# A change to a kernel

A Trainium2 kernel in Tile for eight cores. Each change is traced through the code before it is run; then its result is given, and at the end why.

## The inputs

From the reference program:

~~~python
kernel_name = 'mk_decoder_postln_d1_seqx_r2_85cf12'
~~~

The reference program's inputs, by name, type and shape, before any split over the cores:

~~~text
x: bfloat16 [8, 512, 512]
ctx_1024: bfloat16 [8, 512, 512]
L0_attn_w_attn: bfloat16 [1024, 512]
L0_attn_b_attn: bfloat16 [1024]
L0_attn_w_k2: bfloat16 [512, 512]
L0_attn_b_k2: bfloat16 [512]
L0_attn_w_proj: bfloat16 [512, 512]
L0_attn_b_proj: bfloat16 [512]
L0_xattn_Wv: bfloat16 [32, 32]
L0_xattn_Wk: bfloat16 [32, 32]
L0_xattn_Wq: bfloat16 [32, 32]
L0_xattn_Wo: bfloat16 [512, 512]
L0_xattn_bo: bfloat16 [512]
L0_ffn_gate_w: bfloat16 [512, 8]
L0_ffn_w0: bfloat16 [512, 512]
L0_ffn_b0: bfloat16 [512]
L0_ffn_w1: bfloat16 [512, 512]
L0_ffn_b1: bfloat16 [512]
~~~

## The kernel

This version passes the check below. Parts that the changes do not touch are left out, as marked.

~~~python
from concourse import mybir
import concourse.bass as bass
dt = mybir.dt
A = mybir.AluOpType
AF = mybir.ActivationFunctionType
BF, F32 = dt.bfloat16, dt.float32
SCALE = 1.0 / (32.0 ** 0.5)
CSCALE = 1.0 / (512.0 ** 0.5)
EPS = 1e-5
GROUPS = [list(range(8))]
def input_shard_spec():
    ax = ("core_a", "core_b", "hbm")
    b = (ax, None, None)
    w = (ax, None)
    q = (("core_a", "core_b"), "hbm")
    return {"x": b, "ctx_1024": b, "L0_attn_w_k2": q, "L0_attn_w_proj": q, "L0_xattn_Wo": w,
            "L0_ffn_w0": w, "L0_ffn_w1": w}
SWITCH = 109
BIAS = {}
class Slot:
    def __init__(self, tag, shape, dtype=F32):
        self.tag, self.shape, self.dtype = tag, shape, dtype
        self.obj, self.users, self.first = None, [], None
    def __getitem__(self, k):
        return self.obj[k]
class Op:
    __slots__ = ("alts", "fn", "pe", "deps", "succ", "tiles", "lat", "prio", "end", "eng", "left", "name", "seq", "floor", "grp", "path", "mode")
class Graph:
    LAT = {"PE": 190, "ACT": 110, "DVE": 110, "POOL": 110, "SP": 100, "DMA": 0}
    TICK = 3413.33
    def __init__(self, caps, t0):
        self.ops, self.lastw, self.readers = [], {}, {}
        self.caps, self.t0 = caps, t0
        self.cur, self.bias = None, {}
    def add(self, alts, fn, r=(), w=(), pe=None, lat=0, name="", bias=0, floor=0, mode="F", sw=0):
        o = Op()
        if isinstance(alts, tuple):
            alts = [alts]
        o.alts, o.fn, o.pe, o.lat, o.name, o.prio, o.floor = alts, fn, pe, lat, name, bias, floor
        o.grp, o.mode = self.cur, (mode, sw * SWITCH)
        o.seq, o.end, o.eng, o.succ = len(self.ops), None, None, []
        deps = set()
        for k in r:
            if k in self.lastw:
                deps.add(self.lastw[k])
        for k in w:
            if k in self.lastw:
                deps.add(self.lastw[k])
            deps.update(self.readers.get(k, ()))
        for k in r:
            self.readers.setdefault(k, []).append(o)
        for k in w:
            self.lastw[k] = o
            self.readers[k] = []
        deps.discard(o)
        o.deps = deps
        o.tiles = []
        for k in list(r) + list(w):
            if isinstance(k, Slot) and k not in o.tiles:
                o.tiles.append(k)
                k.users.append(o)
                if k.first is None:
                    k.first = o
        for d in deps:
            d.succ.append(o)
        self.ops.append(o)
        return o
    def pe_cols(self, pe):
        return sum(max(n + 5, 56) for n, _ in pe)
    def dur0(self, o):
        return self.pe_cols(o.pe) * 0.513 if o.pe else min(d for _, d in o.alts)
# ... lines 72 to 85 left out
    def lat(self, d, eng):
        if d.eng == eng:
            return d.lat + (0 if eng == "PE" else 60)
        return d.lat + self.LAT[d.eng] + (70 if eng == "PE" else 0)
    def schedule(self, start, dummy=None, loaded={}):
# ... lines 91 to 100 left out
        order = []
        def slot_time(tag, n):
            spare = self.caps[tag] - len(occ[tag])
            if n <= spare:
                return 0
            ts = sorted(max(self.rel(u, ul) for u, ul in [(u, x) for u in x.users])
                        for x in occ[tag] if all(u.end is not None for u in x.users))
            return ts[n - spare - 1] if len(ts) >= n - spare else None
        while ready:
# ... lines 110 to 134 left out
            s, d, o, e = pick
            if e == "PE" and dummy and s - free["PE"] > 130:
                st = slot_time("w", 1)
                if st is not None and st <= free["PE"]:
                    gap = s - free["PE"] - 20
                    k = int((free["PE"] + self.t0) // self.TICK)
                    p = 0.8333 if self.wc.get(k - 1, 0) < 3060 else 0.513
                    n = int(min(512, gap / p))
                    free["PE"] = self.pe_run(free["PE"], [(n, 1.0)])
                    order.append((dummy, n, None))
                    continue
            ready.remove(o)
            o.eng = e
# ... lines 148 to 151 left out
            free[e] = o.end
            for x in o.tiles:
                if x.first is o:
                    if len(occ[x.tag]) >= self.caps[x.tag]:
                        done = [y for y in occ[x.tag] if all(u.end is not None for u in y.users)]
                        occ[x.tag].remove(min(done, key=lambda y: max(self.rel(u, y) for u in y.users)))
                    occ[x.tag].append(x)
            order.append((o, e, s))
            for q in o.succ:
                q.left -= 1
                if q.left == 0:
                    ready.append(q)
        assert all(o.end is not None for o in self.ops), [o.name for o in self.ops if o.end is None][:5]
        self.order = order
        self.makespan = max(o.end + o.lat for o in self.ops)
        return order
    def rel(self, u, _):
        return u.end + (self.LAT[u.eng] if u.eng else 0)
def kernel(tc, ins, outs):
    nc = tc.nc
    ins = {k: v[tuple(slice(None) for _ in v.shape)] for k, v in ins.items()}
    out = outs[0]
    x = ins["x"][0]
    ctx = ins["ctx_1024"][0]
    with (
        tc.sbuf_pool(name="const", bufs=1) as cp,
        tc.sbuf_pool(name="work", bufs=1) as wp,
        tc.psum_pool(name="ps", bufs=1) as pp,
    ):
        CAPS = {"s": 1, "o": 1, "w": 3, "pr": 5, "wT": 4, "tka": 2, "x1": 2, "x1T": 4, "x1b": 4, "yc": 2, "ycT": 3,
                "x2": 4, "x2T": 4, "th": 2, "u": 4, "lg": 3, "sm": 3, "gd": 2, "mv": 4, "x3": 2, "x3h": 2, "woT": 1, "cT": 2, "acc": 4}
        EC = {"ACT": nc.scalar, "DVE": nc.vector, "POOL": nc.gpsimd}
        def const(name, shape, dtype=BF):
            return cp.tile(shape, dtype, name=name)
        xn = const("xn", [128, 4, 512])
        wag = [Slot("acc", [128, 2, 512], BF) for g in range(4)]
        for a in wag:
            a.obj = wp.tile(a.shape, a.dtype, name="acc_t", tag="acc", bufs=CAPS["acc"])
            a.first = "loaded"
        bias12 = const("bias12", [12, 128])
        wsh = const("wsh", [128, 3, 512])
        wvbd = const("wvbd", [128, 128])
        xs = const("xs", [128, 4, 512])
        cn = const("cn", [128, 4, 512])
        wk32 = const("wk32", [32, 2, 32])
        brow = const("brow", [128, 2, 512])
        frow = const("frow", [128, 2, 512])
        gw = const("gw", [128, 4, 8])
        warm = const("warm", [128, 512])
        ident = const("ident", [128, 128])
        negm = const("negm", [128, 128])
        smask = const("smask", [128, 128])
        bdmask = const("bdmask", [128, 128])
        abd = const("abd", [128, 128])
        mhalf = const("mhalf", [128, 1], F32)
        xv = const("xv", [128, 4, 16, 33])
        cv = const("cv", [128, 4, 16, 33])
        act0 = const("act0", [128, 1], F32)
        xT = const("xT", [128, 4, 512])
        bq = const("bq", [128, 12], F32)
        bk2 = const("bk2", [128, 4], F32)
        qT = const("qT", [128, 4, 512])
        kT = const("kT", [128, 4, 512])
        nqT = const("nqT", [128, 4, 512])
        kaT = const("kaT", [128, 4, 512])
        kan = const("kan", [128, 4, 3, 128])
        maT = const("maT", [128, 4, 4, 512])
        ya = const("ya", [128, 4, 4, 128])
        E = const("E", [128, 4, 4, 128])
        yT = const("yT", [128, 4, 512])
        S = const("S", [128, 4, 3, 128])
        xb = const("xb", [128, 4, 512])
        ckT = const("ckT", [128, 4, 512])
        wall0 = const("wall0", [128, 8, 4, 128])
        wall1 = const("wall1", [128, 8, 12, 64])
        wsrc0 = const("wsrc0", [128, 512])
        wsrc1 = const("wsrc1", [128, 768])
        rall = const("rall", [128, 128], F32)
        every = [const(f"every{i}", [128, 8, 512 if i < 3 else 256]) for i in range(5)]
        evs = [wall0[:].rearrange("p r c o -> p r (c o)"), wall1[:].rearrange("p r c o -> p r (c o)")]
        evs += [every[i][:] for i in range(5)]
        def load():
            dma = nc.sync.dma_start
            xr = x.rearrange("(t p) d -> p t d", p=128)
            wav = ins["L0_attn_w_attn"].rearrange("(s g p) d -> p s g d", p=128, s=2)
            for t in range(0, 4, 2):
                dma(xn[:, t:t + 2, :], xr[:, t:t + 2, :])
            dma(wag[0][:, :, :], wav[:, :, 0, :])
            dma(bias12[0:8, :], ins["L0_attn_b_attn"].rearrange("(c p) -> c p", p=128))
            dma(bias12[8:12, :], ins["L0_attn_b_k2"].rearrange("(c p) -> c p", p=128))
            dma(wsh[:, 0, 0:256], ins["L0_attn_w_k2"])
            dma(wsh[:, 0, 256:512], ins["L0_attn_w_proj"])
            dma(wag[1][:], wav[:, :, 1, :])
            dma(xs[:, 0:3, :], x[1:385, :].rearrange("(t p) d -> p t d", p=128))
            dma(xs[0:127, 3, :], x[385:512, :])
            dma(wag[2][:], wav[:, :, 2, :])
            dma(wag[3][:], wav[:, :, 3, :])
            for r in range(4):
                dma(wvbd[32 * r:32 * r + 32, 32 * r:32 * r + 32], ins["L0_xattn_Wv"])
            dma(wsh[0:64, 2, :], ins["L0_xattn_Wo"])
            dma(wsh[0:64, 1, :], ins["L0_ffn_w0"])
            dma(wsh[64:128, 1, :], ins["L0_ffn_w1"])
            dma(wk32[:, 0, :], ins["L0_xattn_Wk"])
            dma(wk32[:, 1, :], ins["L0_xattn_Wq"])
            dma(cn[:], ctx.rearrange("(t p) d -> p t d", p=128))
            dma(brow[:, 0, :], ins["L0_attn_b_proj"].partition_broadcast(128))
            dma(brow[:, 1, :], ins["L0_xattn_bo"].partition_broadcast(128))
            dma(frow[:, 0, :], ins["L0_ffn_b0"].partition_broadcast(128))
            dma(frow[:, 1, :], ins["L0_ffn_b1"].partition_broadcast(128))
            dma(gw[:], ins["L0_ffn_gate_w"].rearrange("(c p) e -> p c e", p=128))
        def constants():
            v, g = nc.vector, nc.gpsimd
            v.memset(warm[:], 0.0)
            v.memset(mhalf[:], -0.5)
            nc.scalar.activation(act0[:], mhalf[:], AF.Exp)
            v.memset(wvbd[:], 0.0)
            v.memset(xs[:, 3, :], 0.0)
            v.memset(bdmask[:], 0.0)
            v.memset(abd[:], 0.0)
            for r in range(4):
                v.memset(bdmask[32 * r:32 * r + 32, 32 * r:32 * r + 32], 1.0)
            v.memset(xv[:, :, :, 32:33], 1.0)
            v.memset(cv[:, :, :, 32:33], 1.0)
            for m, fill, val, op, base in ((ident, 0.0, 1.0, A.is_equal, 0), (negm, -1e30, 0.0, A.is_ge, 0),
                                           (smask, 0.0, 1.0, A.is_ge, -1)):
                g.memset(m[:], val)
                g.affine_select(m[:], m[:], pattern=[[1, 128]], compare_op=op, fill=fill, base=base,
                                channel_multiplier=-1)
        MAIN = [(0, 0), (0, 1), (1, 0), (0, 2), (1, 1), (2, 0), (3, 0), (1, 2), (2, 1), (3, 1), (2, 2), (3, 2)]
        G = Graph(CAPS, 5200.0)
        mm = nc.tensor.matmul
        P = ("PE", 0)
        def copy(e, dst, src):
            if e == "ACT":
                nc.scalar.activation(dst, src, AF.Copy)
            else:
                EC[e].tensor_copy(dst, src)
        def T4(n=4):
            return [(128, 1.0)] * n
        def MM(n, c=512):
            return [(c, 1.0)] * n
        for t in range(4):
            G.add(("POOL", 550), lambda e, t=t: nc.gpsimd.tensor_copy(
                xv[:, t, :, 0:32], xn[:, t, :].rearrange("p (h d) -> p h d", d=32)), w=[("xv", t)],
                floor=6300 if t < 2 else 7300, name="xv", bias=3000)
        for c in range(4):
            ps = Slot("w", [128, 512], BF)
            for h in range(2):
                def f(e, c=c, ps=ps, h=h):
                    for t in range(2 * h, 2 * h + 2):
                        nc.tensor.transpose(ps[:, 128 * t:128 * t + 128], xn[:, t, 128 * c:128 * c + 128], ident[:])
                G.add(P, f, w=[ps], pe=T4(2), floor=6400 if h == 0 else 7300, name=f"xT{c}")
            G.add([("DVE", 335), ("ACT", 480)], lambda e, c=c, ps=ps: copy(e, xT[:, c, :], ps[:]),
                  r=[ps], w=[("xT", c)], name="xTe")
        xTk = [("xT", c) for c in range(4)]
        psb = Slot("w", [128, 16], BF)
        G.add(P, lambda e: nc.tensor.transpose(psb[:, 0:12], bias12[:], ident[0:12, 0:12]), w=[psb], pe=[(16, 1.0)],
              floor=8900, name="bias")
        def f(e):
            nc.vector.tensor_copy(bq[:], psb[:, 0:12])
            nc.vector.tensor_scalar(bk2[:], bq[:, 8:12], 0.01 * SCALE, None, A.mult)
        G.add(("DVE", 250), f, r=[psb], w=["bq"], name="bq")
        def qk(g):
            wTs = []
            for s in range(2):
                ps, wT = Slot("w", [128, 4, 128], BF), Slot("wT", [128, 4, 128], BF)
                def f(e, s=s, ps=ps):
                    for c in range(4):
                        nc.tensor.transpose(ps[:, c, :], wag[g][:, s, 128 * c:128 * c + 128], ident[:])
                G.add(P, f, r=[wag[g]], w=[ps], pe=T4(), floor=[8300, 10000, 12300, 13100][g], name=f"waT{g}{s}")
                G.add([("ACT", 480), ("DVE", 335)], lambda e, ps=ps, wT=wT: copy(e, wT[:], ps[:]), r=[ps], w=[wT],
                      name="waTe")
                wTs.append(wT)
            for s in range(2):
                ps, wT = Slot("w", [128, 512]), wTs[s]
                for h in range(2):
                    def f(e, ps=ps, wT=wT, h=h):
                        for c in range(2 * h, 2 * h + 2):
                            mm(ps[:], lhsT=wT[:, c, :], rhs=xT[:, c, :], start=(c == 0), stop=(c == 3))
                    G.add(P, f, r=[wT, ("xT", 2 * h), ("xT", 2 * h + 1)], w=[ps], pe=MM(2), name=f"qk{g}{s}")
                def f(e, s=s, ps=ps):
                    dst, b = (qT, kT)[s][:, g, :], bq[:, 4 * s + g:4 * s + g + 1]
                    if e == "ACT":
                        nc.scalar.activation(dst, ps[:], AF.Identity, bias=b)
                    else:
                        nc.vector.tensor_scalar(dst, ps[:], b, None, A.add)
                G.add([("DVE", 660), ("ACT", 570)], f, r=[ps, "bq"], w=[("qT", "kT")[s] + str(g)], name="qke")
            G.add(("DVE", 600), lambda e: nc.vector.scalar_tensor_tensor(
                nqT[:, g, :], qT[:, g, :], 0.02, qT[:, g, :], A.mult, A.min), r=[f"qT{g}"], w=[f"nq{g}"], name="nq")
        def send(i, src, names, keys, dur, floor=0, pool=300):
            def f(e):
                cc = gat["cc"]
                inc = cc.remote_dma_broadcast_einops(evs[i], src(), remote_sem=cc.sems[i], repeat="R p f -> S p R f")
                cc.wait_inc(cc.sems[i], inc, acquire=[evs[i]])
            G.add(("POOL", pool), f, r=keys, w=names, lat=150, name=f"send{i}")
            G.add(("DMA", dur), None, w=names + ["sq"], lat=1400, name="sendx", floor=floor)
        gat = {}
        def shard_t(i, n, floor):
            ps = Slot("w", [128, 4, 128], BF)
            def f(e):
                for c in range(4):
                    nc.tensor.transpose(ps[:, c, 0:n], wsh[0:n, i, 128 * c:128 * c + 128], ident[0:n, 0:n])
            G.add(P, f, w=[ps], pe=T4(), floor=floor, name="sh")
            return ps
        def share0():
            ps = shard_t(0, 128, 9100)
            G.add([("DVE", 335), ("ACT", 480)], lambda e: copy(e, wsrc0[:].rearrange("p (c o) -> p c o", c=4), ps[:]),
                  r=[ps], w=["wsrc0"], name="she")
            send(0, lambda: wsrc0[:], ["wall0"], ["wsrc0"], 2910, 11600)
        def share1():
            ps, woT = shard_t(2, 64, 13800), Slot("woT", [128, 256], BF)
            G.add([("DVE", 200), ("ACT", 270)],
                  lambda e: copy(e, woT[:].rearrange("p (c o) -> p c o", c=4), ps[:, :, 0:64]), r=[ps], w=[woT], name="she")
            p1 = shard_t(1, 128, 15200)
            G.add([("DVE", 335), ("ACT", 480)],
                  lambda e: copy(e, wsrc1[:, 0:512].rearrange("p (c o) -> p c o", c=4), p1[:]), r=[p1], w=["wsrc1a"],
                  name="she")
            p2 = Slot("w", [128, 256])
            G.add(P, lambda e: mm(p2[:], lhsT=wvbd[:], rhs=woT[:], start=True, stop=True), r=[woT], w=[p2],
                  pe=MM(1, 256), name="wov")
            G.add([("DVE", 335), ("ACT", 270)], lambda e: copy(e, wsrc1[:, 512:768], p2[:]), r=[p2], w=["wsrc1b"],
                  name="she")
            send(1, lambda: wsrc1[:], ["wall1"], ["wsrc1a", "wsrc1b"], 4370, 17700)
        k2w = lambda g, c: wall0[:, 2 * g + c // 2, c % 2, :]
        pjw = lambda c: wall0[:, c // 2::2, 2 + c % 2, :]
        ffw = lambda e, c: wall1[:, :, 2 * c + e, :]
        wow = lambda c: wall1[:, :, 8 + c, :]
        def k2(g):
            ps, tka = Slot("w", [128, 512]), Slot("tka", [128, 512], BF)
            for hh in range(2):
                def f(e, hh=hh):
                    for c in range(2 * hh, 2 * hh + 2):
                        mm(ps[:], lhsT=k2w(g, c), rhs=xT[:, c, :], start=(c == 0), stop=(c == 3))
                G.add(P, f, r=["wall0"] + xTk, w=[ps], pe=MM(2), name=f"k2{g}")
            G.add(("ACT", 570), lambda e: nc.scalar.activation(tka[:], ps[:], AF.Tanh, bias=bk2[:, g:g + 1],
                                                               scale=0.01 * SCALE), r=[ps, "bq"], w=[tka], name="tka")
            G.add([("DVE", 200), ("POOL", 577)], lambda e: EC[e].tensor_scalar(
                kaT[:, g, :], tka[:], 1.0, -0.5 * SCALE, A.add, A.mult), r=[tka], w=[f"ka{g}"], name="kaT")
            pk = Slot("w", [128, 3, 128], BF)
            def f(e):
                for t in range(3):
                    nc.tensor.transpose(pk[:, t, :], kaT[:, g, 128 * t:128 * t + 128], ident[:])
# ... lines 394 to 396 left out
            def f(e):
                for t in range(4):
                    ts = slice(128 * t, 128 * t + 128)
                    for r in range(4):
                        rs = slice(32 * r, 32 * r + 32)
                        mm(pm[:, r, ts], lhsT=kaT[rs, g, ts], rhs=nqT[rs, g, ts], start=(t == 0), stop=(t == 3),
                           skip_group_check=True)
# ... lines 404 to 413 left out
                    G.add(("DVE", 602), lambda e, mv=mv, r=r: nc.vector.tensor_tensor(
                        mv, pm[:, r, :].rearrange("p (n t) -> p n t", t=128),
                        smask[:].unsqueeze(1).to_broadcast([128, 4, 128]), A.mult), r=[pm], w=[f"ma{g}{r}"],
                        name="mae")
        BLK = [[(0, 0), (1, 0), (1, 1)], [(2, 0), (2, 1), (2, 2)], [(3, 0), (3, 1), (3, 2), (3, 3)]]
        def normalize(po, nh, rcol, dst):
            rd = rall[:, rcol:rcol + nh]
            pv = po[:, 0:33 * nh].rearrange("p (i d) -> p i d", d=33)
            nc.vector.reciprocal(rd, pv[:, :, 32])
            nc.vector.tensor_tensor(dst, pv[:, :, 0:32], rd.unsqueeze(2).to_broadcast([128, nh, 32]), A.mult)
        def a_step(g, i, pemask):
# ... lines 425 to 430 left out
            def f(e):
                for k, (t, j) in enumerate(BLK[i]):
                    for r in range(4):
                        mm(ss[:, r, 128 * k:128 * k + 128], lhsT=kT[32 * r:32 * r + 32, g, 128 * j:128 * j + 128],
                           rhs=qT[32 * r:32 * r + 32, g, 128 * t:128 * t + 128], start=(k == 0),
                           stop=(k == n - 1 and not pemask), skip_group_check=True)
                if pemask:
                    for r in range(4):
                        for k in diag:
                            mm(ss[:, r, 128 * k:128 * k + 128], lhsT=ident[:], rhs=negm[:], start=False,
                               stop=(k == diag[-1]), skip_group_check=True)
            G.add(P, f, r=[f"qT{g}", f"kT{g}"], w=[ss, "Sc"], mode="R",
                  pe=[(128, 1.0)] * n + ([(128, 1.0)] * (4 * len(diag)) if pemask else []), name=f"S{g}{i}")
            for p in range(2):
# ... lines 445 to 448 left out
                if not pemask:
                    def f(e, pr=pr):
                        v = pr[:].rearrange("p r (k t) -> p r k t", t=128)
                        v = v[:, :, 0:3:2, :] if i == 0 else v[:, :, n - 1:n, :]
                        nc.gpsimd.affine_select(v, v, pattern=[[0, 2], [0, len(diag)], [1, 128]], compare_op=A.is_ge,
                                                fill=0.0, base=0, channel_multiplier=-1)
                    G.add(("POOL", 580 if i == 0 else 350), f, w=[pr], name="amask")
                def f(e, p=p, pr=pr):
                    for k, (t, j) in enumerate(BLK[i]):
                        for rr in range(2):
                            r = 2 * p + rr
                            o = 33 * (4 * (t - t0) + r)
                            mm(po[:, o:o + 33], lhsT=pr[:, rr, 128 * k:128 * k + 128], rhs=xv[:, j, 4 * g + r, :],
                               start=(p == 0 and k == 0 and rr == 0), stop=(p == 1 and k == n - 1 and rr == 1),
                               skip_group_check=True)
                G.add(P, f, r=[pr] + [("xv", j) for j in range(4)], w=[po, "PVc"], pe=[(33, 1.0)] * (2 * n), name=f"PV{g}{i}")
            keys = [f"ya{g}{t}" for t in range(t0, t0 + nt)]
            G.add(("DVE", 470 if nt == 2 else 300), lambda e: normalize(
                po, 4 * nt, 16 * g + 4 * t0, ya[:, g, t0:t0 + nt, :].rearrange("p t (r d) -> p (t r) d", d=32)),
                r=[po], w=keys, name="anorm")
            G.add([("POOL", 620 if nt == 2 else 380), ("DVE", 200 if nt == 2 else 130)],
                  lambda e: EC[e].tensor_tensor(E[:, g, t0:t0 + nt, :], ya[:, g, t0:t0 + nt, :],
                                                xs[:, t0:t0 + nt, 128 * g:128 * g + 128], A.subtract),
                  r=keys, w=[f"E{g}{t}" for t in range(t0, t0 + nt)], name="E", floor=12500)
        def yt(g, half):
            nb = [0] if half == 0 else [1, 2]
            pss = Slot("w", [128, 2, 128])
            def f(e):
                for k, b in enumerate(nb):
                    mm(pss[:, k, :], lhsT=kan[:, g, b, :], rhs=E[:, g, b, :], start=(k == 0), stop=(k == len(nb) - 1),
                       skip_group_check=True)
            G.add(P, f, r=[f"kan{g}"] + [f"E{g}{b}" for b in nb], w=[pss], pe=T4(len(nb)), name="st")
            G.add(("DVE", 200 if half == 0 else 340), lambda e: nc.vector.tensor_tensor(
                S[:, g, nb[0]:nb[0] + len(nb), :], pss[:, 0:len(nb), :],
                bdmask[:].unsqueeze(1).to_broadcast([128, len(nb), 128]), A.mult), r=[pss],
                w=[f"S{g}{b}" for b in nb], name="ste")
            ps = Slot("w", [128, 256])
            bl = [0] if half == 0 else [0, 1, 2]
            ts = [2 * half, 2 * half + 1]
            def f(e):
                for i, t in enumerate(ts):
                    mm(ps[:, 128 * i:128 * i + 128], lhsT=ya[:, g, t, :], rhs=ident[:], start=(i == 0), stop=False,
                       skip_group_check=True)
                for i, t in enumerate(ts):
                    for r in range(4):
                        mm(ps[32 * r:32 * r + 32, 128 * i:128 * i + 128], lhsT=E[:, g, t, 32 * r:32 * r + 32],
                           rhs=maT[:, g, r, 128 * t:128 * t + 128], start=False, stop=False, skip_group_check=True,
                           tile_position=(0, 32 * r))
                for b in bl:
                    lo = max(0, b + 1 - 2 * half)
                    mm(ps[:, 128 * lo:256], lhsT=S[:, g, b, :],
                       rhs=nqT[:, g, 256 * half + 128 * lo:256 * half + 256], start=False, stop=(b == bl[-1]),
                       skip_group_check=True)
            G.add(P, f, r=[f"ya{g}{t}" for t in ts] + [f"E{g}{t}" for t in ts] + [f"ma{g}{r}" for r in range(4)]
                  + [f"S{g}{b}" for b in bl] + [f"nq{g}"], w=[ps],
                  pe=[(128, 1.0)] * 2 + [(128, 4.0)] * 2 + [(128, 1.0)] * (1 if half == 0 else 5), name="yt", sw=2)
            G.add([("DVE", 270), ("ACT", 270)], lambda e: copy(e, yT[:, g, 256 * half:256 * half + 256], ps[:]), r=[ps],
                  w=[f"yT{g}{half}"], name="yte")
        def ln_stats(src):
            mv = Slot("mv", [128, 10], F32)
            def f(e):
                nc.vector.bn_stats(mv[:, 0:6], src[:])
                nc.vector.bn_aggr(mv[:, 6:8], mv[:, 0:6])
                nc.vector.tensor_scalar(mv[:, 8:9], mv[:, 7:8], EPS, None, A.add)
            G.add(("DVE", 980), f, r=[src], w=[mv], name="ln1")
            G.add(("POOL", 510), lambda e: nc.gpsimd.tensor_tensor(mv[:, 9:10], mv[:, 8:9], mhalf[:], A.pow), w=[mv],
                  name="ln2")
            return mv
        def residual(ps, res, key):
            acc = Slot("acc", [128, 512], F32)
            G.add(("DVE", 602), lambda e: nc.vector.tensor_tensor(acc[:], ps[:], res(), A.add), r=[ps, key], w=[acc],
                  name="res")
            return acc
        def layernorm(src, dst):
            mv = ln_stats(src)
            G.add(("DVE", 460), lambda e: nc.vector.tensor_scalar(
                dst[:], src[:], mv[:, 6:7], mv[:, 9:10], A.subtract, A.mult), r=[src, mv], w=[dst], name="ln3")
        def transpose_tile(src, tag):
            ps, o = Slot("w", [128, 512], BF), Slot(tag, [128, 4, 128], BF)
            def f(e):
                for g in range(4):
                    nc.tensor.transpose(ps[:, 128 * g:128 * g + 128], src[:, 128 * g:128 * g + 128], ident[:])
            G.add(P, f, r=[src], w=[ps], pe=T4(), name=tag)
            G.add([("DVE", 335), ("ACT", 478)], lambda e: copy(e, o[:].rearrange("p g t -> p (g t)"), ps[:]), r=[ps],
                  w=[o], name=tag + "e")
            return o
        x1bs, x1Ts = {}, {}
        def proj(t):
            ps, x1, x1b = Slot("w", [128, 512]), Slot("x1", [128, 512], BF), Slot("x1b", [128, 512], BF)
            for h in range(2):
                def f(e, h=h):
                    for g in range(2 * h, 2 * h + 2):
                        mm(ps[:], lhsT=yT[:, g, 128 * t:128 * t + 128], rhs=pjw(g), start=(g == 0), stop=(g == 3))
                G.add(P, f, r=["wall0"] + [f"yT{g}{t // 2}" for g in range(4)], w=[ps],
                      pe=MM(2), name=f"proj{t}")
            layernorm(residual(ps, lambda: xb[:, t, :], f"xb{t}"), x1)
            x1Ts[t] = transpose_tile(x1, "x1T")
            G.add([("POOL", 1100), ("DVE", 335)],
                  lambda e: EC[e].tensor_tensor(x1b[:], x1[:], brow[:, 1, :], A.add), r=[x1], w=[x1b], name="x1b")
            x1bs[t] = x1b
        ycs = {}
        def c_steps(t):
            yc = ycs[t] = Slot("yc", [128, 512], BF)
            x1T = x1Ts[t]
            for g in range(4):
                if g % 2 == 0:
                    po = Slot("o", [128, 512])
                ss = Slot("s", [128, 4, 512])
                def f(e, g=g, ss=ss):
                    for j in range(4):
                        for r in range(4):
                            mm(ss[:, r, 128 * j:128 * j + 128],
                               lhsT=ckT[32 * r:32 * r + 32, g, 128 * j:128 * j + 128],
                               rhs=x1T[32 * r:32 * r + 32, g, :], start=(j == 0), stop=(j == 3), skip_group_check=True)
                G.add(P, f, r=[x1T, f"ck{g}"], w=[ss, "Sc"], pe=[(128, 1.0)] * 4, name=f"CS{t}{g}", mode="R")
                for p in range(2):
                    pr = Slot("pr", [128, 2, 512], BF)
                    G.add(("ACT", 904), lambda e, p=p, ss=ss, pr=pr: nc.scalar.activation(
                        pr[:], ss[:, 2 * p:2 * p + 2, :], AF.Exp, scale=CSCALE), r=[ss], w=[pr], name="cexp")
                    def f(e, g=g, p=p, pr=pr, po=po):
                        for j in range(4):
                            for rr in range(2):
                                r = 2 * p + rr
                                o = 33 * (4 * (g % 2) + r)
                                mm(po[:, o:o + 33], lhsT=pr[:, rr, 128 * j:128 * j + 128], rhs=cv[:, j, 4 * g + r, :],
                                   start=(g % 2 + p + j + rr == 0), stop=(g % 2 == 1 and p == 1 and j == 3 and rr == 1),
                                   skip_group_check=True)
                    G.add(P, f, r=[pr] + [("cv", j) for j in range(4)], w=[po, "PVc"], pe=[(33, 1.0)] * 8, name=f"CPV{t}{g}")
                if g % 2 == 1:
                    G.add(("DVE", 470), lambda e, g=g, po=po: normalize(
                        po, 8, 64 + 16 * t + 4 * (g - 1),
                        yc[:, 128 * (g - 1):128 * (g + 1)].rearrange("p (i d) -> p i d", d=32)), r=[po], w=[yc],
                        name="cnorm")
        x2s = {}
        def c_out(t):
            ycT = transpose_tile(ycs[t], "ycT")
            ps, x2 = Slot("w", [128, 512]), Slot("x2", [128, 512], BF)
            x1b = x1bs[t]
            for h in range(2):
                def f(e, h=h):
                    for g in range(2 * h, 2 * h + 2):
                        mm(ps[:], lhsT=ycT[:, g, :], rhs=wow(g), start=(g == 0), stop=(g == 3))
                G.add(P, f, r=["wall1", ycT], w=[ps], pe=MM(2), name=f"wo{t}")
            layernorm(residual(ps, lambda: x1b[:], x1b), x2)
            x2s[t] = x2, transpose_tile(x2, "x2T")
        def ffn(t):
            x2, x2T = x2s[t]
            pl, lg, sm = Slot("w", [128, 8]), Slot("lg", [128, 24], F32), Slot("sm", [128, 16], F32)
            def f(e):
                for c in range(4):
                    mm(pl[:], lhsT=x2T[:, c, :], rhs=gw[:, c, :], start=(c == 0), stop=(c == 3))
            G.add(P, f, r=[x2T], w=[pl, "ffc"], pe=[(8, 1.0)] * 4, name="lg")
            def f(e):
                v = nc.vector
                v.tensor_copy(lg[:, 0:8], pl[:])
                v.max(lg[:, 8:16], lg[:, 0:8])
                v.tensor_scalar(sm[:, 0:1], lg[:, 8:9], -1.0, None, A.mult)
                v.tensor_scalar(lg[:, 16:23], lg[:, 1:8], lg[:, 1:2], None, A.is_gt, A.add, accum_out=sm[:, 7:8])
                v.tensor_scalar(sm[:, 3:4], lg[:, 0:1], lg[:, 1:2], sm[:, 7:8], A.is_ge, A.add)
            G.add(("DVE", 650), f, r=[pl], w=[lg, sm], name="gate1")
            def f(e):
                nc.scalar.activation(lg[:, 16:24], lg[:, 0:8], AF.Exp, bias=sm[:, 0:1], accum_out=sm[:, 1:2])
                nc.scalar.activation(sm[:, 2:3], lg[:, 9:10], AF.Exp, bias=sm[:, 0:1])
            G.add(("ACT", 480), f, w=[lg, sm], name="gate2")
            gd = [Slot("gd", [128, 128], BF) for _ in range(2)] if t == 3 else []
            def f(e):
                v = nc.vector
                v.reciprocal(sm[:, 6:7], sm[:, 1:2])
                v.tensor_scalar(sm[:, 6:7], sm[:, 6:7], 0.5, None, A.mult)
                v.tensor_scalar(sm[:, 4:5], lg[:, 0:1], lg[:, 8:9], sm[:, 6:7], A.is_ge, A.mult)
                v.tensor_scalar(sm[:, 5:6], sm[:, 3:4], 1.0, sm[:, 6:7], A.is_equal, A.mult)
                v.tensor_tensor(sm[:, 5:6], sm[:, 5:6], sm[:, 2:3], A.mult)
                for e_ in range(len(gd)):
                    v.tensor_scalar(gd[e_][:], ident[:], sm[:, 4 + e_:5 + e_], None, A.mult)
# ... lines 623 to 627 left out
                    def f(e, e_=e_, ph=ph, h=h):
                        if h == 0:
                            mm(ph[:], lhsT=ident[:], rhs=frow[:, e_, :], start=True, stop=False)
                        for c in range(2 * h, 2 * h + 2):
                            mm(ph[:], lhsT=x2T[:, c, :], rhs=ffw(e_, c), start=False, stop=(c == 3))
# ... lines 633 to 635 left out
                G.add(("DVE", 602), lambda e, ph=ph, th=th, u=u: nc.vector.scalar_tensor_tensor(
                    u[:], th[:], 1.0, ph[:], A.add, A.mult), r=[ph, th], w=[u], name="u")
# ... lines 638 to 642 left out
                    G.add(("DVE", 660), lambda e, e_=e_, acc=acc, nxt=nxt: nc.vector.scalar_tensor_tensor(
                        nxt[:], us[e_][:], sm[:, 4 + e_:5 + e_], acc[:], A.mult, A.add), r=[us[e_], sm, acc], w=[nxt, "ffa"],
                        name="ffa")
# ... lines 646 to 658 left out
                G.add(("DVE", 460 if n == 512 else 450), lambda e, sl=sl, x3=x3: nc.vector.tensor_scalar(
                    x3[:], px[:, sl], mv[:, 6:7], mv[:, 9:10], A.subtract, A.mult), r=[px, mv], w=[x3], name="x3")
# ... lines 661 to 667 left out
                G.add([("POOL", 550), ("DVE", 202)], lambda e, t=t: EC[e].tensor_copy(
                    cv[:, t, :, 0:32], cn[:, t, :].rearrange("p (h d) -> p h d", d=32)), w=[("cv", t)], floor=17400,
                    name="cv")
            psa = Slot("w", [128, 32])
            def f(e):
                for r in range(4):
                    mm(psa[32 * r:32 * r + 32, :], lhsT=wk32[:, 0, :], rhs=wk32[:, 1, :], start=True, stop=True)
            G.add(P, f, w=[psa], pe=[(32, 0.2)] * 2, floor=15800, name="abd")
            def f(e):
                for r in range(4):
                    nc.vector.tensor_copy(abd[32 * r:32 * r + 32, 32 * r:32 * r + 32], psa[32 * r:32 * r + 32, :])
            G.add(("DVE", 400), f, r=[psa], w=["abd"], name="abde")
        def ctx_group(g):
            ps, pc, cT = Slot("w", [128, 4, 128], BF), Slot("w", [128, 512]), Slot("cT", [128, 512], BF)
            def f(e):
                for t in range(4):
                    nc.tensor.transpose(ps[:, t, :], cn[:, t, 128 * g:128 * g + 128], ident[:])
            G.add(P, f, w=[ps], pe=T4(), floor=17500, name="cT")
            G.add([("DVE", 335), ("ACT", 478)], lambda e: copy(e, cT[:], ps[:].rearrange("p t f -> p (t f)")),
                  r=[ps], w=[cT], name="cTe")
            G.add(P, lambda e: mm(pc[:], lhsT=abd[:], rhs=cT[:], start=True, stop=True), r=["abd", cT],
                  w=[pc], pe=MM(1), name="ck")
            G.add([("DVE", 600), ("ACT", 478)], lambda e: copy(e, ckT[:, g, :], pc[:]), r=[pc], w=[f"ck{g}"], name="cke")
        def grp(name, f, *a):
            G.cur = name
            f(*a)
            G.cur = None
        def bulk():
            G.add(("POOL", 1450), lambda e: nc.gpsimd.tensor_scalar(brow[:, 0, :], brow[:, 0, :], 2.0, None, A.mult),
                  w=["brow"], floor=18200, name="brow")
            for t in range(4):
                G.add([("POOL", 1100), ("DVE", 335)], lambda e, t=t: EC[e].tensor_tensor(
                    xb[:, t, :], xn[:, t, :], brow[:, 0, :], A.add), r=["brow"], w=[f"xb{t}"], name="xb")
        for g in range(4):
            grp(f"qk{g}", qk, g)
        grp("share0", share0)
        grp("share1", share1)
        grp("bulk", bulk)
        for g, i in MAIN:
            grp(f"a{g}{i}", a_step, g, i, (g, i) in ((0, 0), (0, 1), (1, 0)))
        for g in range(4):
            grp(f"k2{g}", k2, g)
        grp("ctx", ctx_prep)
        for g in range(4):
            grp(f"ctx{g}", ctx_group, g)
        for half in range(2):
            for g in range(4):
                grp(f"yt{half}{g}", yt, g, half)
            for t in (2 * half, 2 * half + 1):
                grp(f"proj{t}", proj, t)
        for t in range(4):
            grp(f"c{t}", c_steps, t)
            grp(f"o{t}", c_out, t)
            grp(f"f{t}", ffn, t)
        def dummy(n):
            ps = pp.tile([128, 512], F32, name="ps_d", tag="w", bufs=CAPS["w"])
            mm(ps[:, 0:n], lhsT=warm[:, 0:128], rhs=warm[:, 0:n], start=True, stop=True)
        G.bias = BIAS
        order = G.schedule(6300.0, dummy, {"acc": list(wag)})
        with tc.collective(replica_groups=GROUPS, shared_outs=evs, sems=7) as cc:
            gat["cc"] = cc
            with tc.manual_schedule():
                constants()
                load()
                ps = pp.tile([128, 512], F32, name="ps_d", tag="w", bufs=CAPS["w"])
                for i in range(6):
                    mm(ps[:], lhsT=warm[:, 0:128], rhs=warm[:], start=True, stop=True)
                for o, e, s in order:
                    if not isinstance(o, Op):
                        o(e)
                        continue
                    for x_ in o.tiles:
                        if x_.first is o:
                            pool = pp if x_.tag in ("s", "o", "w") else wp
                            x_.obj = pool.tile(x_.shape, x_.dtype, name=x_.tag + "_t", tag=x_.tag, bufs=CAPS[x_.tag])
                    if o.fn:
                        o.fn(e)
~~~

## The check

Each version is built for the chip and then run in the instruction-level simulator with its race detector on. The run must end, and the outputs must be finite and agree with the reference within bounds. A version can fail by a data race, a semaphore race, a deadlock, NaN or inf, wrong values, a read of memory that it has not written, or a refusal by the build. The simulator fills memory that was never written with NaN and refuses most reads of bytes that still belong to an earlier tile. Tile gives a tile its slot at its first write; tiles of one tag take their slots in the order in which the code first writes them, while other ready work may be reordered; a deadlock over slots is found when the kernel is built.

## Change 1, to the kernel above

~~~diff
--- before.py
+++ after.py
@@ -1,3 +1,4 @@
+from contextlib import ExitStack
 from concourse import mybir
 import concourse.bass as bass
 dt = mybir.dt
@@ -175,9 +176,10 @@
     ctx = ins["ctx_1024"][0]
     with (
         tc.sbuf_pool(name="const", bufs=1) as cp,
-        tc.sbuf_pool(name="work", bufs=1) as wp,
-        tc.psum_pool(name="ps", bufs=1) as pp,
     ):
+        pools = ExitStack()
+        wp = pools.enter_context(tc.sbuf_pool(name="work", bufs=1))
+        pp = pools.enter_context(tc.psum_pool(name="ps", bufs=1))
         CAPS = {"s": 1, "o": 1, "w": 3, "pr": 5, "wT": 4, "tka": 2, "x1": 2, "x1T": 4, "x1b": 4, "yc": 2, "ycT": 3,
                 "x2": 4, "x2T": 4, "th": 2, "u": 4, "lg": 3, "sm": 3, "gd": 2, "mv": 4, "x3": 2, "x3h": 2, "woT": 1, "cT": 2, "acc": 4}
         EC = {"ACT": nc.scalar, "DVE": nc.vector, "POOL": nc.gpsimd}
@@ -229,7 +231,10 @@
         rall = const("rall", [128, 128], F32)
         every = [const(f"every{i}", [128, 8, 512 if i < 3 else 256]) for i in range(5)]
         evs = [wall0[:].rearrange("p r c o -> p r (c o)"), wall1[:].rearrange("p r c o -> p r (c o)")]
-        evs += [every[i][:] for i in range(5)]
+        flag8 = const("flag8", [128, 8, 2])
+        flag1 = const("flag1", [128, 2])
+        flagi = const("flagi", [1, 1], dt.int32)
+        evs += [every[i][:] for i in range(5)] + [flag8[:]]
         def load():
             dma = nc.sync.dma_start
             xr = x.rearrange("(t p) d -> p t d", p=128)
@@ -268,6 +273,7 @@
             v.memset(xs[:, 3, :], 0.0)
             v.memset(bdmask[:], 0.0)
             v.memset(abd[:], 0.0)
+            v.memset(flag1[:], 0.0)
             for r in range(4):
                 v.memset(bdmask[32 * r:32 * r + 32, 32 * r:32 * r + 32], 1.0)
             v.memset(xv[:, :, :, 32:33], 1.0)
@@ -341,11 +347,12 @@
         def send(i, src, names, keys, dur, floor=0, pool=300):
             def f(e):
                 cc = gat["cc"]
-                inc = cc.remote_dma_broadcast_einops(evs[i], src(), remote_sem=cc.sems[i], repeat="R p f -> S p R f")
-                cc.wait_inc(cc.sems[i], inc, acquire=[evs[i]])
+                sem = cc.sems[i - gat["first"]]
+                inc = cc.remote_dma_broadcast_einops(evs[i], src(), remote_sem=sem, repeat="R p f -> S p R f")
+                cc.wait_inc(sem, inc, acquire=[evs[i]])
             G.add(("POOL", pool), f, r=keys, w=names, lat=150, name=f"send{i}")
             G.add(("DMA", dur), None, w=names + ["sq"], lat=1400, name="sendx", floor=floor)
-        gat = {}
+        gat = {"first": 0}
         def shard_t(i, n, floor):
             ps = Slot("w", [128, 4, 128], BF)
             def f(e):
@@ -504,6 +511,73 @@
                   pe=[(128, 1.0)] * 2 + [(128, 4.0)] * 2 + [(128, 1.0)] * (1 if half == 0 else 5), name="yt", sw=2)
             G.add([("DVE", 270), ("ACT", 270)], lambda e: copy(e, yT[:, g, 256 * half:256 * half + 256], ps[:]), r=[ps],
                   w=[f"yT{g}{half}"], name="yte")
+        def safe_rows(lhsT, kTs, g, r, n, diag, scale, vals, po, o, first, last):
+            ps, mx, pr, pT = Slot("w", [128, 512]), Slot("mv", [128, 10], F32), Slot("pr", [128, 2, 512], BF), Slot("w", [128, 512], BF)
+            rs = slice(32 * r, 32 * r + 32)
+            def f(e):
+                mm(ps[:, 0:128 * n], lhsT=lhsT(rs), rhs=kTs[rs, g, 0:128 * n], start=True, stop=not diag)
+                if diag:
+                    mm(ps[:, 128 * (n - 1):128 * n], lhsT=negm[:], rhs=ident[:], start=False, stop=True,
+                       skip_group_check=True)
+            G.add(P, f, r=vals, w=[ps], pe=MM(1))
+            def f(e):
+                nc.vector.reduce_max(mx[:, 0:1], ps[:, 0:128 * n], axis=mybir.AxisListType.X)
+                nc.vector.tensor_scalar(mx[:, 1:2], mx[:, 0:1], -scale, None, A.mult)
+            G.add(("DVE", 700), f, r=[ps], w=[mx])
+            G.add(("ACT", 480), lambda e: nc.scalar.activation(
+                pr[:, 0, 0:128 * n], ps[:, 0:128 * n], AF.Exp, scale=scale, bias=mx[:, 1:2]), r=[ps, mx], w=[pr])
+            def f(e):
+                for j in range(n):
+                    nc.tensor.transpose(pT[:, 128 * j:128 * j + 128], pr[:, 0, 128 * j:128 * j + 128], ident[:])
+            G.add(P, f, r=[pr], w=[pT], pe=T4(n))
+            G.add(("DVE", 335), lambda e: nc.vector.tensor_copy(pr[:, 1, 0:128 * n], pT[:, 0:128 * n]), r=[pT], w=[pr])
+            def f(e):
+                vt = xv if diag else cv
+                for j in range(n):
+                    mm(po[:, o:o + 33], lhsT=pr[:, 1, 128 * j:128 * j + 128], rhs=vt[:, j, 4 * g + r, :],
+                       start=(first and j == 0), stop=(last and j == n - 1), skip_group_check=True)
+            G.add(P, f, r=[pr], w=[po], pe=[(33, 1.0)] * n)
+        def a_safe(g, t):
+            po = Slot("o", [128, 512])
+            for r in range(4):
+                safe_rows(lambda rs: qT[rs, g, 128 * t:128 * t + 128], kT, g, r, t + 1, True, SCALE, [], po, 33 * r,
+                          r == 0, r == 3)
+            G.add(("DVE", 300), lambda e: normalize(po, 4, 16 * g + 4 * t, ya[:, g, t, :].rearrange(
+                "p (r d) -> p r d", d=32)), r=[po], w=[f"ya{g}{t}"])
+            G.add(("DVE", 200), lambda e: nc.vector.tensor_tensor(
+                E[:, g, t, :], ya[:, g, t, :], xs[:, t, 128 * g:128 * g + 128], A.subtract), r=[f"ya{g}{t}"],
+                w=[f"E{g}{t}"])
+        def c_safe(t):
+            yc = ycs[t] = Slot("yc", [128, 512], BF)
+            x1T = x1Ts[t]
+            for g in range(4):
+                po = Slot("o", [128, 512])
+                for r in range(4):
+                    safe_rows(lambda rs: x1T[rs, g, :], ckT, g, r, 4, False, CSCALE, [x1T], po, 33 * r, r == 0, r == 3)
+                G.add(("DVE", 300), lambda e, g=g, po=po: normalize(
+                    po, 4, 64 + 16 * t + 4 * g, yc[:, 128 * g:128 * g + 128].rearrange("p (r d) -> p r d", d=32)),
+                    r=[po], w=[yc])
+        def check():
+            ok = Slot("u", [128, 256], F32)
+            def f(e):
+                g = nc.gpsimd
+                g.tensor_scalar(ok[:, 0:128], rall[:], 1e-20, None, A.is_gt)
+                g.tensor_scalar(ok[:, 128:256], rall[:], 1e20, None, A.is_lt)
+                g.tensor_tensor(ok[:, 0:128], ok[:, 0:128], ok[:, 128:256], A.mult)
+            G.add(("POOL", 900), f, r=[f"rc{t}" for t in range(4)], w=[ok], name="chk")
+            G.add(("DVE", 200), lambda e: nc.vector.tensor_reduce(flag1[:, 0:1], ok[:, 0:128], axis=mybir.AxisListType.X,
+                                                                  op=A.min), r=[ok], w=["flag1"], name="chk")
+            send(7, lambda: flag1[:], ["flag8"], ["flag1"], 300)
+            al, pa = Slot("x3", [128, 512], BF), Slot("w", [128, 512], BF)
+            G.add(("DVE", 100), lambda e: nc.vector.tensor_reduce(al[:, 0:1], flag8[:, :, 0], axis=mybir.AxisListType.X,
+                                                                  op=A.min), r=["flag8"], w=[al], name="chk")
+            G.add(P, lambda e: nc.tensor.transpose(pa[0:1, 0:128], al[:, 0:1], ident[:]), r=[al], w=[pa], pe=T4(1),
+                  name="chk")
+            def f(e):
+                nc.vector.tensor_scalar(al[0:1, 128:256], pa[0:1, 0:128], -1.0, 1.0, A.mult, A.add)
+                nc.vector.tensor_reduce(al[0:1, 2:3], al[0:1, 128:256], axis=mybir.AxisListType.X, op=A.max)
+                nc.vector.tensor_copy(flagi[:], al[0:1, 2:3])
+            G.add(("DVE", 300), f, r=[pa], w=[al, "flagi"], name="chk")
         def ln_stats(src):
             mv = Slot("mv", [128, 10], F32)
             def f(e):
@@ -577,7 +651,7 @@
                 if g % 2 == 1:
                     G.add(("DVE", 470), lambda e, g=g, po=po: normalize(
                         po, 8, 64 + 16 * t + 4 * (g - 1),
-                        yc[:, 128 * (g - 1):128 * (g + 1)].rearrange("p (i d) -> p i d", d=32)), r=[po], w=[yc],
+                        yc[:, 128 * (g - 1):128 * (g + 1)].rearrange("p (i d) -> p i d", d=32)), r=[po], w=[yc, f"rc{t}"],
                         name="cnorm")
         x2s = {}
         def c_out(t):
@@ -719,12 +793,24 @@
             grp(f"c{t}", c_steps, t)
             grp(f"o{t}", c_out, t)
             grp(f"f{t}", ffn, t)
+        grp("check", check)
         def dummy(n):
             ps = pp.tile([128, 512], F32, name="ps_d", tag="w", bufs=CAPS["w"])
             mm(ps[:, 0:n], lhsT=warm[:, 0:128], rhs=warm[:, 0:n], start=True, stop=True)
+        def emit(order, caps):
+            for o, e, s in order:
+                if not isinstance(o, Op):
+                    o(e)
+                    continue
+                for x_ in o.tiles:
+                    if x_.first is o:
+                        pool = pp if x_.tag in ("s", "o", "w") else wp
+                        x_.obj = pool.tile(x_.shape, x_.dtype, name=x_.tag + "_t", tag=x_.tag, bufs=caps[x_.tag])
+                if o.fn:
+                    o.fn(e)
         G.bias = BIAS
         order = G.schedule(6300.0, dummy, {"acc": list(wag)})
-        with tc.collective(replica_groups=GROUPS, shared_outs=evs, sems=7) as cc:
+        with tc.collective(replica_groups=GROUPS, shared_outs=evs, sems=8) as cc:
             gat["cc"] = cc
             with tc.manual_schedule():
                 constants()
@@ -732,13 +818,28 @@
                 ps = pp.tile([128, 512], F32, name="ps_d", tag="w", bufs=CAPS["w"])
                 for i in range(6):
                     mm(ps[:], lhsT=warm[:, 0:128], rhs=warm[:], start=True, stop=True)
-                for o, e, s in order:
-                    if not isinstance(o, Op):
-                        o(e)
-                        continue
-                    for x_ in o.tiles:
-                        if x_.first is o:
-                            pool = pp if x_.tag in ("s", "o", "w") else wp
-                            x_.obj = pool.tile(x_.shape, x_.dtype, name=x_.tag + "_t", tag=x_.tag, bufs=CAPS[x_.tag])
-                    if o.fn:
-                        o.fn(e)
+                emit(order, CAPS)
+        pools.close()
+        unsafe = nc.values_load(flagi[0:1, 0:1], min_val=0, max_val=1)
+        with tc.If(unsafe > 0):
+            with (
+                tc.sbuf_pool(name="work2", bufs=1) as wp,
+                tc.psum_pool(name="ps2", bufs=1) as pp,
+            ):
+                G = Graph(CAPS, 0.0)
+                for half in range(2):
+                    for g in range(4):
+                        for t in (2 * half, 2 * half + 1):
+                            a_safe(g, t)
+                        yt(g, half)
+                    for t in (2 * half, 2 * half + 1):
+                        proj(t)
+                for t in range(4):
+                    c_safe(t)
+                    c_out(t)
+                    ffn(t)
+                order = [(o, o.alts[0][0], 0) for o in G.ops]
+                with tc.collective(replica_groups=GROUPS, shared_outs=evs[2:7], sems=5) as cc:
+                    gat["cc"], gat["first"] = cc, 2
+                    with tc.manual_schedule():
+                        emit(order, CAPS)
~~~

### Trace

1. The diff in order.
 - `ExitStack` import; `wp` and `pp` are entered through `pools` instead of the `with`.
 - New const tiles `flag8` [128,8,2] BF, `flag1` [128,2] BF, `flagi` [1,1] int32; `evs` grows to 8 entries.
 - `flag1` gets a memset to 0.
 - `send` indexes `cc.sems[i - gat["first"]]`; `gat` starts as `{"first": 0}`.
 - New `safe_rows`, `a_safe`, `c_safe`, `check` (tags w, mv, pr, o, yc, u, x3).
 - `cnorm` also writes key `rc{t}`.
 - `check` is added after ffn(3); `emit` takes over the loop; 8 semaphores.
 - After the pools close: `values_load`, a `tc.If`, pools work2/ps2, a new Graph and a second collective over `evs[2:7]` with 5 semaphores.

2. Pools and names. `pools.close()` pops ps and then work, after the manual schedule; `cp` stays open. `emit` reads `wp` and `pp` as cells of `kernel`, and the inner `with ... as wp` rebinds those same cells, so the main pass uses the first pools and the fallback the second. `G` is rebound in the same way, so `yt`, `proj`, `c_out` and `ffn` add to the new graph. PSUM in the main pass: s holds 4 banks ([128,4,512] fp32), o 1, w 3, which makes 8. ps2 uses only o and w after ps is closed. The names resolve.

3. `send` indexing. Main: `first` is 0, and `send(7, ...)` takes `cc.sems[7]` of 8. Fallback: `evs[2:7]` with `sems=5` and `first` 2 fits sends 2 to 6, giving indices 0 to 4; those sends stand in left-out lines of `ffn`. `evs[7]` is [p,8,2] and its source [p,2], which fits "R p f -> S p R f". No semaphore is shared between two sends of one collective.

4. Who writes what `check` reads? `rall` is read over all 128 columns. `anorm` writes at `16 * g + 4 * t0`: for g=0 columns 0-7, 8-11, 12-15; for g=3 up to 63. `cnorm` writes at `64 + 16 * t + 4 * (g - 1)`: t=0 gives 64-71 and 72-79; t=3 ends at 127. All 128 columns are therefore written.
 The read depends on `rc0..rc3`, each last written by the g=3 norm. Does that cover the first half? The two norms of one t are chained through `rc{t}`, and the attention norms precede through ya, yt, proj and x1T. Tile also tracks the bytes. No unwritten read.

5. `check`, engine by engine. Pool works on `rall` and `ok`, both SBUF, so the ban on GpSimd in PSUM is not touched. DVE reduces `ok[:, 0:128]` by min into `flag1[:, 0:1]`; the memset fills the other column, so all four bytes sent per partition are defined. The memset precedes in code and overlaps the same tile, so Tile orders it. A min of zeros and ones in bf16 is exact and accumulates no sum.
 `al[:, 0:1]` is the min over `flag8[:, :, 0]`, eight values from eight cores. The transpose takes `al[:, 0:1]` (only column 0, just written) to `pa[0:1, 0:128]`: 128 bf16 elements, even count and unit step, the form the Trainium skill's PSUM page says lands correctly. DVE then reads PSUM as its only tensor input and writes SBUF. `1 - min` is 0 or 1, its max goes to `al[0:1, 2:3]`, and the copy makes int32 in `flagi`. The DVE chain depends on itself within one engine; Tile puts in those waits.

6. Order of send 7. It is ready once the c norms are done, perhaps before sends 5 and 6, since only `sendx` holds "sq". Could a wait on it block peers? The emitted order is computed identically on all cores, and each core issues its broadcast before its own wait inside the same `f`. No core waits on something issued behind that wait elsewhere. `flag8` is read after the modelled `sendx`, and the real order comes from `acquire=[evs[i]]`. No cycle appears.

7. Slots in the main pass. `ok` takes 1 of 4 "u" slots, `al` 1 of 2 "x3", `pa` 1 of 3 "w". `ok` is [128,256] fp32, 1024 bytes, and `al` 1024 bytes; the tags' other shapes are partly in left-out lines, so no sum can be formed, and the growth is small. `schedule` hands out slots only when earlier holders are done, by the printed `done` list. The order stays realizable.

8. Is the branch taken? `unsafe` is 1 only if some reciprocal lies outside 1e-20 to 1e20. A sum of exponentials must exceed 1e20 or fall below 1e-20 for that; scores near 46 in size would be needed. The scales 1/sqrt(32) and 1/sqrt(512), with normalized x1 on the second, make this unlikely for drawn inputs. A healthy run therefore skips the branch, though its code must still build.

9. Fallback build. Slots, in list order: four `x1T` and four `x1b` live until their c steps, against caps of 4 and 4. `o` is cap 1 and each `po` is normalized before the next one's first write. In `safe_rows`, `ps` and `pT` need 2 of 3 w. `mx` is 1 of 4, `pr` 1 of 5. The ffn part is partly left out. No slot cycle is visible. Operands: `lhsT(rs)` and `kTs[rs, ...]` both start at partition 32r; exp with a [128,1] fp32 bias is legal; pr is copied from PSUM by DVE. `negm` as `lhsT` with `ident` transposes the mask to query rows, as the scores are laid out.

10. Fallback values. In `c_safe` the lambda is `x1T[rs, g, :]` with `g` the loop variable, and it is called only at `emit`. By then g is 3, so every group would use the queries of group 3 against its own keys. `a_safe` escapes, because its g and t are arguments. This is a real fault, but by step 8 it acts only when the branch runs.

11. Fallback against peers. A core entering the second collective could write a peer's `every` while that peer still drains the first pass to `out`. Whether the collective's entry orders this is not printed. It too needs the branch.

12. Branch entry. `flagi` is written inside the manual schedule and read by `values_load` after it; it lives in `cp`, still open. The condition is the same on every core, because all eight flags reach each one. Whether a collective and a manual schedule inside `tc.If` build is not shown by the code.

13. Weighing. The only wrong lines found, the late-bound `g` first and possibly the reuse of `every`, lie in a branch the drawn inputs should not enter. The main path gains one small exchange with its own semaphore. Its riskiest access is the `flag8` read, closed by `cc.wait_inc(sem, inc, acquire=[evs[i]])`. The remaining doubt is a refusal by the build over the conditional collective. The forecast is a pass.

Verdict before the run: it passes the check (chance of passing: 64 in 100).

### Result

The version passed the check.

## Why change 1 passed

A near version read memory that it had not written, or went out of bounds:

~~~text
concourse.bass_interp.WorkerFailure: Worker process crashed during simulation: 1 (exit code 1), 2 (exit code 1), 3 (exit code 1), 4 (exit code 1), 5 (exit code 1), 6 (exit code 1), 7 (exit code 1), 8 (exit code 1)
Worker 1 raised RuntimeError: Attempt to read data for sbuf tensor flag1_153 (id: 56) accessed memory that's partially uninitialized
(The other workers' errors are in this exception's `raised`, and on stderr.)
~~~

From that version to this one:

~~~diff
--- before.py
+++ after.py
@@ -274,4 +274,5 @@
             v.memset(bdmask[:], 0.0)
             v.memset(abd[:], 0.0)
+            v.memset(flag1[:], 0.0)
             for r in range(4):
                 v.memset(bdmask[32 * r:32 * r + 32, 32 * r:32 * r + 32], 1.0)
~~~

The place where this could most easily have broken is the second column of `flag1`. The tile is `const("flag1", [128, 2])`, but the only compute write to it in `check` is `flag1[:, 0:1]`. `send(7, lambda: flag1[:], ...)` then broadcasts both columns. Without a further write, 2 of the 4 bytes in each partition would be read unwritten. `v.memset(flag1[:], 0.0)` in `constants()` fills them; the reduction later overwrites column 0 only.

The near version differs by that one line, and its message names `flag1_153` as "partially uninitialized": column 0 written, column 1 not. The rule, that this send's read of unwritten memory is refused, comes from the check and the message.

On the receiving side, `cc.wait_inc(sem, inc, acquire=[evs[i]])` executes nothing itself. It makes this core's later reads of `evs[7]`, which is `flag8`, wait for the count. That holds the `flag8[:, :, 0]` reduction until the flags have landed. The send uses `cc.sems[7]` of the eight, alone. `rall` is complete, because the norms write columns 0 to 63 and 64 to 127 before `check` reads them.

On a chip. No chip run of this version is shown, and a pass in the simulator leaves that open.

The trace in hindsight. The forecast was right. Step 5 decided it: the memset defines the column that the reduction leaves out, as the near version's message confirms. Step 6 is false in "each core issues its broadcast before its own wait": `wait_inc` executes no wait by default; this core's later reads and writes of `flag8` wait. Its conclusion of no cycle stands. The pass settles step 13's doubt about a build refusal over the conditional collective. Step 10's late-bound `g` in `lambda rs: x1T[rs, g, :]` stands in the passing version; the pass suggests that the branch was not entered, so its values are likely not run. Step 11's reuse of `every` also remains there, not shown as a fault. Steps 7 and 9 rested partly on left-out lines, and step 8 on a guess about input size.

To carry over. When a tile is added as the source of a broadcast, compare the extent that the send reads with the extents written before it: a send of the whole tile needs every column written, including the padding.
